# A change to a kernel

A Trainium2 kernel in raw Bass. Each change is traced through the code before it is run; then its result is given, and at the end why.

## The inputs

From the reference program:

~~~python
kernel_name = 'mk_cond_resid_d2_seqx_r4_6290b4'
~~~

The reference program's inputs, by name, type and shape:

~~~text
x: float32 [8, 256, 1024]
itok_B_2_6: int32 [8]
itok_B_0_7: int32 [8]
L0_cond_W_gate: float32 [2752, 1024]
L0_cond_W_up: float32 [2752, 1024]
L0_cond_W_down: float32 [1024, 2752]
L0_cond_A_gate: float32 [1, 16, 16, 1024]
L0_cond_B_gate: float32 [1, 16, 2752, 16]
L0_cond_A_up: float32 [1, 16, 16, 1024]
L0_cond_B_up: float32 [1, 16, 2752, 16]
L0_cond_A_down: float32 [1, 16, 16, 2752]
L0_cond_B_down: float32 [1, 16, 1024, 16]
L1_cond_W: float32 [1024, 1024]
L1_cond_Wr: float32 [8, 1024]
L1_cond_A: float32 [8, 16, 1024]
L1_cond_B: float32 [8, 1024, 16]
~~~

## The kernel

This version passes the check below. Parts that the changes do not touch are left out, as marked.

~~~python
from contextlib import ExitStack
import concourse.bass as bass
from concourse import mybir
P = 128
D = 1024
F = 2752
KT = D // P
FULL = F // P
TAIL = F - FULL * P
FT = FULL + 1
SEQ = 256
NSEQ = 8
HALVES = 2
SEQ_HALF = NSEQ // HALVES
CHUNKS = 2
CH = 2 * SEQ
NT = CHUNKS * CH
RANK = 16
ADAPTERS = 16
EXPERTS = 8
LANG_BIAS = 5.0
SCALING = 2.0
LORA_SCALE = 0.5
GU = 2 * FULL + 1
LB = GU + 1
BLOCKS = (FULL - 1) // 2
G_RANK, G_GATE0, G_BLOCK, PER_BLOCK = 0, 1, 2, 13
G_UP_A, G_GATE_B, G_UP_B, G_GATE_NEXT, G_LDOWN, G_DOWN = 0, 1, 2, 3, 4, 5
G_UP_LAST = G_BLOCK + PER_BLOCK * BLOCKS
G_TAIL = G_UP_LAST + 1
G_LDOWN_LAST = G_TAIL + 1
G_DOWN_LAST = G_LDOWN_LAST + 1
G_ROUTER = G_DOWN_LAST + KT
G_EXPERTS = G_ROUTER + 1
G_LOGITS_T = G_EXPERTS + 1
G_GATES_T = G_LOGITS_T + 1
G_OUT = G_GATES_T + 1
GROUPS = G_OUT + KT
S_GATE0, S_RANK, S_UP0, S_GATE1, S_BLOCK, STAGES_BLOCK = 0, 1, 2, 3, 4, 6
S_DOWN_LAST = S_BLOCK + STAGES_BLOCK * BLOCKS
S_DOWN_TAIL = S_DOWN_LAST + 1
S_BDOWN = S_DOWN_TAIL + 1
S_EXPERTS = S_BDOWN + 2
S_EXPERTS_B = S_EXPERTS + 1
S_OUT = S_EXPERTS_B + 1
STAGES = S_OUT + KT
RING = 3
LOADED = 96
assert STAGES % RING == 0 and LB % 2 == 0
USES = (2 * BLOCKS + 6, 2 * BLOCKS + 6, 5 * BLOCKS + 7, 4 * BLOCKS + 6)
RING4 = (2, 3, 1, 0)
# ... lines 52 to 54 left out
U_TAIL = 2 * BLOCKS + 1
U_ROUTER = 4 * BLOCKS + 2
U_EXPERTS = 2 * BLOCKS + 3
U_LOGITS_T = 2 * BLOCKS + 4
U_GATES_T = 2 * BLOCKS + 5
def last_block(j):
    p = RING4[j % 4]
    return p, FIRST4[p] + j // 4
def out_tile(o):
    p = RING3[o % 3]
    return p, FIRST3[p] + o // 3
ROUTE_STEPS = 11
ALU = mybir.AluOpType
ACT = mybir.ActivationFunctionType
F32 = mybir.dt.float32
F32R = mybir.dt.float32r
I32 = mybir.dt.int32
U32 = mybir.dt.uint32
HI, LO = 0, 1
RANKS_AT = 5
LOW_LAG = 3
LORA_AT = 4
PASSES = ((HI, HI), (HI, LO), (LO, HI))
RANK_PASSES = (HI, LO)
def cond_resid_kernel(nc, x_t, w_gu, w_down, a_gu, b_gu, a_down, b_down, w_out, a_exp, b_exp, w_route,
                      adapter_of, language_of, identity, seq_scale, expert_no, out):
    with ExitStack() as ctx:
        def sb(name, shape, dt=F32):
            return ctx.enter_context(nc.sbuf_tensor(name, shape, dt))
        def sem(name):
            return ctx.enter_context(nc.semaphore(name))
        lb_dram = nc.dram_tensor("lb_dram", (HALVES, LB, 2 * RANK, CHUNKS, P), F32).ap()
        xs = [sb("x_hi", [P, KT, NT], F32R), sb("x_lo", [P, KT, NT], F32R)]
        resid = sb("resid", [P, KT, NT])
        act = sb("act", [P, 2, 2, NT], F32R)
        wd = sb("wd", [P, 2, 2, D], F32R)
        ad = sb("ad", [P, 2, P], F32R)
        wt = sb("wt", [P, 2, 2, KT, P], F32R)
        stage = sb("stage", [P, RING, D])
        lb_raw = sb("lb_raw", [3 * 2 * RANK, 2, CHUNKS, P])
        lbw = sb("lbw", [3 * 2 * RANK, 2, CHUNKS, P], F32R)
        ranks = sb("ranks", [3 * 2 * RANK, CHUNKS, 2, CH], F32R)
        ldown = sb("ldown", [P, CH])
        ad_raw = sb("ad_raw", [P, SEQ_HALF, FT, RANK])
        tmp_s = sb("tmp_s", [P, CHUNKS, CH])
        tmp_p = sb("tmp_p", [P, CHUNKS, CH])
# ... lines 101 to 109 left out
        TT = NT // P
# ... lines 111 to 119 left out
        pair = [ctx.enter_context(nc.psum_tensor(f"pair{i}", [P, CHUNKS, CH], F32)) for i in range(4)]
# ... lines 121 to 126 left out
        x_in = [sem(f"x_in{k}") for k in range(KT)]
        out_stored = [sem(f"out_stored{k}") for k in range(KT)]
        rounded = sem("rounded")
        split = sem("split")
# ... lines 131 to 133 left out
        x_rounded = sem("x_rounded")
        x_split = sem("x_split")
        groups_done = sem("groups_done")
        pair_free = [sem(f"pair_free{i}") for i in range(4)]
# ... lines 138 to 146 left out
        route_rounded = sem("route_rounded")
        route_ready = sem("route_ready")
        lang_ready = sem("lang_ready")
        bias_ready = sem("bias_ready")
# ... lines 151 to 154 left out
        def done(half, group, chunk=1):
            return 2 * GROUPS * half + (2 * GROUPS + 2 * group + chunk + 1)
        def done_last_half(half, group):
            return 2 * GROUPS * half + (2 * group + 2)
        def freed(p, half, use, chunk=1):
            return 2 * USES[p] * half + 2 * use + (chunk + 3)
        def free_for(p, half, use, chunk=1):
            return 2 * USES[p] * half + 2 * use + (chunk + 1)
        block = ctx.enter_context(nc.Block())
        @block.gpsimd
        def _(pool):
            def load_x(half, k):
                if half:
                    pool.wait_ge(out_stored[k], 16 * half)
                pool.dma_start(resid[:, k, :], x_t[half, k]).then_inc(x_in[k], 16)
            def gather_lb(half):
                for s in range(SEQ_HALF):
                    chunk, b = divmod(s, 2)
                    n = half * SEQ_HALF + s
                    a = pool.value_load(adapters[0:1, n:n + 1], min_val=0, max_val=ADAPTERS - 1)
                    src = b_gu[bass.ds(a, 1)].rearrange("o r t f -> (o r) t f")
                    dst = lb_dram[half, :, b * RANK:(b + 1) * RANK, chunk, :].rearrange("t r f -> r t f")
                    pool.dma_start(dst, src).then_inc(lb_gathered, 16)
                pool.wait_ge(lb_gathered, 16 * SEQ_HALF * (half + 1))
            def store_out(half, o):
                p, use = out_tile(o)
                pool.wait_ge(pair_free[p], freed(p, half, use))
                pool.dma_start(out[half, o], resid[:, o, :]).then_inc(out_stored[o], 16)
            for k in range(KT):
                load_x(0, k)
            pool.dma_start(scale_of[:, :], seq_scale).then_inc(const_in, 16)
            pool.dma_start(route_raw[:, :, :], w_route).then_inc(const_in, 16)
            pool.dma_start(lang_i[:, :], language_of.to_broadcast([P, NSEQ])).then_inc(const_in, 16)
            pool.dma_start(expert[:, :], expert_no).then_inc(const_in, 16)
            pool.dma_start(ident[:, :], identity).then_inc(const_in, 16)
            pool.wait_ge(adapters_in, 16)
            pool.wait_ge(x_in[KT // 2], 16)
            gather_lb(0)
            gather_lb(1)
            pool.wait_ge(const_in, 16 * 5)
            nc.gpsimd.tensor_copy(lang[:, :], lang_i[:, :]).then_inc(lang_ready, 1)
            pool.wait_ge(lang_ready, 1)
            for n in range(NSEQ):
                last = nc.gpsimd.tensor_scalar(lang_bias[:, n, :], expert[:, :], lang[:, n:n + 1], LANG_BIAS,
                                               ALU.is_equal, ALU.mult)
            last.then_inc(bias_ready, 1)
            nc.gpsimd.tensor_copy(route_w[:, :, HI, :], route_raw[:, :, :]).then_inc(route_rounded, 1)
            pool.wait_ge(route_rounded, 1)
            nc.gpsimd.tensor_tensor(route_w[:, :, LO, :], route_raw[:, :, :], route_w[:, :, HI, :].bitcast(F32), ALU.subtract
                                    ).then_inc(route_ready, 1)
            for o in range(KT - 1):
                store_out(0, o)
                if o >= 2:
                    load_x(1, o - 2)
            load_x(1, KT - 3)
            load_x(1, KT - 2)
            store_out(0, KT - 1)
            load_x(1, KT - 1)
            for o in range(KT):
                store_out(1, o)
            for k in range(KT):
                pool.wait_ge(out_stored[k], 16 * HALVES)
        @block.sync
        def _(sp):
            sp.dma_start(adapters[:, :], adapter_of).then_inc(adapters_in, 16)
            with sp.Fori(0, HALVES) as half:
                stage0 = STAGES * half
                def slot_free(n):
                    sp.wait_ge(split, n + 1)
                def adapter(s):
                    return sp.value_load(adapters[0:1, bass.ds(SEQ_HALF * half + s, 1)],
                                         min_val=0, max_val=ADAPTERS - 1)
                def load(k, base, src):
                    slot_free(base + k)
                    sp.dma_start(stage[:, k % RING, :], src).then_inc(stage_in[k % RING], LOADED)
                def load_lb(e):
                    sp.wait_ge(lb_split, LB * half + e + 1)
                    return e
                def lb_dmas(slot, e):
                    for part in range(3):
                        rows = slice(part * 2 * RANK, (part + 1) * 2 * RANK)
                        sp.dma_start(lb_raw[rows, slot, :, :],
                                     lb_dram[bass.ds(half, 1), bass.ds(e, 1)].rearrange("a b r c f -> (a b r) c f")
                                     ).then_inc(lb_in[slot], 16)
                def one(t, n):
                    return t[bass.ds(n, 1)].rearrange("o p n -> (o p) n")
                load(S_GATE0, stage0, w_gu[0])
                sp.wait_ge(adapters_in, 16)
                of = [adapter(s) for s in range(SEQ_HALF)]
                slot_free(stage0 + S_RANK)
                for s in range(SEQ_HALF):
                    sp.dma_start(stage[:, S_RANK, s * 256:(s + 1) * 256], one(a_gu, of[s])
                                 ).then_inc(stage_in[S_RANK], 32 if s % 2 else 16)
                load(S_UP0, stage0, w_gu[1])
                for s in range(SEQ_HALF):
                    sp.dma_start(ad_raw[:, s, :, :].rearrange("p t r -> p (t r)"), one(a_down, of[s])
                                 ).then_inc(ad_in, 16)
                sp.wait_ge(lb_gathered, 16 * SEQ_HALF * half + 16 * SEQ_HALF)
                for e in range(3):
                    load_lb(e)
                    lb_dmas(e % 2, e)
                    if e == 1:
                        load(S_GATE1, stage0, w_gu[2])
                with sp.Fori(0, BLOCKS) as blk:
                    base = stage0 + STAGES_BLOCK * blk
                    tile = 4 * blk
                    load(S_BLOCK + 0, base, one(w_down, 2 * blk))
                    load(S_BLOCK + 1, base, one(w_gu, tile + 3))
                    load_lb(tile + 3)
# ... lines 264 to 278 left out
                for chunk in range(CHUNKS):
                    n = S_BDOWN + chunk
                    slot_free(stage0 + n)
                    for b in range(2):
                        for part in range(3):
                            row = part * 2 * RANK + b * RANK
                            sp.dma_start(stage[row:row + RANK, n % RING, :], one(b_down, of[2 * chunk + b])
                                         ).then_inc(stage_in[n % RING], 16)
                load(S_EXPERTS, stage0, a_exp)
                load(S_EXPERTS_B, stage0, b_exp)
                for o in range(KT):
                    load(S_OUT + o, stage0, w_out[o])
        @block.tensor
        def _(pe):
            pe.sem_inc(groups_done, 2 * GROUPS)
            pe.sem_inc(xs_free, KT - 1)
            with pe.Fori(0, HALVES) as half:
                def stages_ready(n):
                    pe.wait_ge(split, STAGES * half + n + (RING + 1))
                def banks_free(p, use):
                    pe.wait_ge(pair_free[p], free_for(p, half, use))
                def columns(chunk):
                    return slice(chunk * CH, (chunk + 1) * CH)
                def width_pass(p, slot, k, w, a, start=False, stop=False):
                    for chunk in range(CHUNKS):
                        mm = nc.tensor.matmul(pair[p][:, chunk, :], wt[:, slot, w, k, :], xs[a][:, k, columns(chunk)],
                                              start=start, stop=stop)
                        if stop:
                            mm.then_inc(groups_done, 1)
                    return mm
                def width_product(p, use, slot, stop, also_wait=None):
                    banks_free(p, use)
                    for k in range(KT):
                        if also_wait and k == KT // 2:
                            also_wait()
                        for w, a in PASSES:
                            width_pass(p, slot, k, w, a, start=(k == 0 and (w, a) == (HI, HI)),
                                       stop=(stop and k == KT - 1 and w == LO))
                def lora_tile(p, e, slot, side, last=True):
                    pe.wait_ge(lb_split, LB * half + e + 3)
                    for chunk in range(CHUNKS):
                        mm = nc.tensor.matmul(pair[p][:, chunk, :], lbw[:, slot, chunk, :],
                                              ranks[:, chunk, side, :], start=False, stop=last)
                        if last:
                            mm.then_inc(groups_done, 1)
                def gate_or_up(p, use, n, e, side):
                    stages_ready(n)
                    width_product(p, use, 1 - side, stop=False)
                    lora_tile(p, e, side, side)
                def down_product(p, h, t, tail, stop):
                    if not tail:
                        parts = [(wd[:, t, w, h * P:(h + 1) * P], act[:, t, a]) for w, a in PASSES]
                    else:
                        parts = [(wd[:, t, HI, h * P:(h + 1) * P], act[:, t, HI]),
                                 (wd[0:TAIL, t, LO, h * P:(h + 1) * P], act[0:TAIL, t, HI])]
                    for i, (weights, values) in enumerate(parts):
                        for chunk in range(CHUNKS):
                            last = stop and i == len(parts) - 1
                            mm = nc.tensor.matmul(pair[p][:, chunk, :], weights, values[:, columns(chunk)],
                                                  start=(t == 0 and i == 0), stop=last)
                            if last:
                                mm.then_inc(groups_done, 1)
                def lora_down(p, t, tail):
                    for a in RANK_PASSES[:1 if tail else 2]:
                        for chunk in range(CHUNKS):
                            last = t == 1 and (tail or a == LO)
                            mm = nc.tensor.matmul(pair[p][:, chunk, :], ad[:, t, :], act[:, t, a, columns(chunk)],
                                                  start=(t == 0 and a == HI), stop=last)
                            if last:
                                mm.then_inc(groups_done, 1)
                rank_w = wt[:, 0, :, :, :].rearrange("p c k m -> p (c k) m")
                def rank_pass(k, a):
                    for chunk in range(CHUNKS):
                        mm = nc.tensor.matmul(pair[2][:, chunk, :], rank_w[:, chunk * KT + k, :],
                                              xs[a][:, k, columns(chunk)],
                                              start=(k == 0 and a == HI), stop=(k == KT - 1 and a == LO))
                        if k == KT - 1 and a == LO:
                            mm.then_inc(groups_done, 1)
                def gate0_pass(k, w):
                    if w == HI:
                        pe.wait_ge(x_rounded, 2 * KT * half + k + 1)
                    elif k == 0:
                        stages_ready(S_GATE0)
                    width_pass(0, 1, k, w, HI, start=(k == 0 and w == HI))
                pe.wait_ge(rounded, STAGES * half + S_GATE0 + 1)
                banks_free(0, 0)
                for k in range(KT - 1):
                    gate0_pass(k, HI)
                    if k == RANKS_AT:
                        stages_ready(S_RANK)
                        banks_free(2, 0)
                    if k >= RANKS_AT:
                        rank_pass(k - RANKS_AT, HI)
                    if k >= LOW_LAG:
                        gate0_pass(k - LOW_LAG, LO)
                for k in range(KT - 1 - LOW_LAG, KT - 1):
                    gate0_pass(k, LO)
                for k in range(KT - 1 - RANKS_AT, KT - 1):
                    rank_pass(k, HI)
                for k in range(KT - 1):
                    pe.wait_ge(x_split, 2 * KT * half + k + 1)
                    rank_pass(k, LO)
                gate0_pass(KT - 1, HI)
                gate0_pass(KT - 1, LO)
                rank_pass(KT - 1, HI)
                pe.wait_ge(x_split, 2 * KT * half + KT)
                rank_pass(KT - 1, LO)
                for k in range(KT):
                    width_pass(0, 1, k, HI, LO)
                stages_ready(S_UP0)
                banks_free(1, 0)
                for k in range(KT):
                    if k == LORA_AT:
                        pe.wait_ge(lora_split, 4 * half + 2)
                        lora_tile(0, 0, 0, 0)
                    for w, a in PASSES:
                        width_pass(1, 0, k, w, a, start=(k == 0 and (w, a) == (HI, HI)))
                lora_tile(1, 1, 1, 1)
                with pe.Fori(0, BLOCKS) as blk:
                    st = STAGES_BLOCK * blk
                    gate_or_up(0, 2 * blk + 1, S_GATE1 + st, 4 * blk + 2, 0)
                    gate_or_up(1, 2 * blk + 1, S_BLOCK + 1 + st, 4 * blk + 3, 1)
                    gate_or_up(0, 2 * blk + 2, S_BLOCK + 2 + st, 4 * blk + 4, 0)
                    stages_ready(S_BLOCK + 3 + st)
                    pe.wait_ge(act_split, 4 * (BLOCKS + 1) * half + 4 * blk + 4)
                    for g in range(1 + KT):
                        p, use = (2, 5 * blk + 1 + g // 2) if g % 2 == 0 else (3, 4 * blk + g // 2)
                        banks_free(p, use)
                        for t in range(2):
                            if g == 0:
# ... lines 409 to 411 left out
                    gate_or_up(1, 2 * blk + 2, S_BLOCK + 4 + st, 4 * blk + 5, 1)
                stages_ready(S_DOWN_LAST - 1)
                width_product(0, U_TAIL, 1, stop=False)
                lora_tile(0, LB - 2, 0, 0, last=False)
                lora_tile(0, LB - 1, 1, 1)
                b_down_w = wt[0:3 * 2 * RANK, 1, :, :, :].rearrange("p c k m -> p c (k m)")
                def last_first(j):
                    p, use = last_block(j)
                    banks_free(p, use)
                    if j == 0:
                        lora_down(p, 0, tail=False)
                    else:
                        down_product(p, j - 1, 0, tail=False, stop=False)
                def last_second(j):
                    p, _ = last_block(j)
                    if j == 0:
                        lora_down(p, 1, tail=True)
                    else:
                        down_product(p, j - 1, 1, tail=True, stop=False)
                def last_lora(j):
                    p, _ = last_block(j)
                    for chunk in range(CHUNKS):
                        nc.tensor.matmul(pair[p][:, chunk, :], b_down_w[:, chunk, (j - 1) * P:j * P],
                                         ranks[:, chunk, 0, :], start=False, stop=True).then_inc(groups_done, 1)
                stages_ready(S_DOWN_LAST)
                pe.wait_ge(act_split, 4 * (BLOCKS + 1) * half + 4 * BLOCKS + 2)
                for j in range(4):
                    last_first(j)
                stages_ready(S_DOWN_TAIL)
                pe.wait_ge(act_split, 4 * (BLOCKS + 1) * half + 4 * BLOCKS + 4)
                for j in range(4):
                    last_second(j)
                last_first(4)
                last_second(4)
                stages_ready(S_BDOWN + 1)
                pe.wait_ge(lora_split, 4 * half + 4)
                for j in range(1, 5):
                    last_lora(j)
                for j in range(5, KT + 1):
                    last_first(j)
                    last_second(j)
                    last_lora(j)
                pe.wait_ge(route_ready, 1)
                banks_free(3, U_ROUTER)
                for a, there in ((HI, x_rounded), (LO, x_split)):
                    for k in range(KT):
                        pe.wait_ge(there, 2 * KT * half + KT + k + 1)
                        for chunk in range(CHUNKS):
                            last = k == KT - 1 and a == LO
# ... lines 461 to 467 left out
                def before_transposes():
                    pe.wait_ge(pair_free[3], freed(3, half, U_ROUTER))
                    banks_free(0, U_LOGITS_T)
                width_product(1, U_EXPERTS, 0, stop=True, also_wait=before_transposes)
# ... lines 472 to 478 left out
                def out_main(o):
                    p, use = out_tile(o)
                    stages_ready(S_OUT + o)
                    width_product(p, use, (o + 1) % 2, stop=False)
                def out_lora(o):
                    p, use = out_tile(o)
                    if o == 0:
                        pe.wait_ge(hg_split, 2 * half + 2)
                    if o == KT - 1:
                        banks_free(p, use)
# ... lines 489 to 496 left out
                out_main(0)
                pe.wait_ge(route_step, ROUTE_STEPS * half + ROUTE_STEPS)
                banks_free(0, U_GATES_T)
                for chunk in range(CHUNKS):
# ... lines 501 to 523 left out
        def _(sc):
            def copy(dst, src, **kw):
                return nc.scalar.activation(dst, src, ACT.Copy, **kw)
            sc.sem_inc(pair_free[0], 2)
            with sc.Fori(0, HALVES) as half:
                stage0 = STAGES * half
                def arrived(k, base):
                    h, blk = base
                    sc.wait_ge(stage_in[k % RING],
                               LOADED * (STAGES // RING) * h + LOADED * (STAGES_BLOCK // RING) * blk
                               + LOADED * (k // RING + 1))
                def round_wt(k, blk, slot, free_at):
                    sc.wait_ge(groups_done, free_at)
                    arrived(k, (half, blk))
                    copy(wt[:, slot, HI, :, :].rearrange("p k m -> p (k m)"), stage[:, k % RING, :]
                         ).then_inc(rounded, 1)
                def round_lb(slot, e, in_count):
                    sc.wait_ge(lb_in[slot], in_count)
                    copy(lbw[:, slot, :, :], lb_raw[:, slot, :, :]).then_inc(lb_rounded, 1)
                def lb_count(e_half, blk=0):
                    return 48 * (LB // 2) * half + 48 * 2 * blk + 48 * (e_half // 2 + 1)
                def round_wd(k, blk, t, free_at, tile):
                    sc.wait_ge(groups_done, free_at)
                    arrived(k, (half, blk))
                    copy(wd[:, t, HI, :], stage[:, k % RING, :])
                    sc.wait_ge(ad_in, 64 * half + 64)
                    copy(ad[:, t, :].rearrange("p (c a b r) -> p c a b r", c=CHUNKS, a=2, b=2)[:, :, HI, :, :],
                         ad_raw[:, :, bass.ds(tile, 1), :].rearrange("p (c b) o r -> p c b (o r)", c=CHUNKS)
                         ).then_inc(rounded, 1)
                def silu(group, use, s_free):
                    for chunk in range(CHUNKS):
                        sc.wait_ge(groups_done, done(half, group, chunk))
                        sc.wait_ge(pair_free[1], free_for(1, half, s_free, chunk))
                        nc.scalar.activation(tmp_s[:, chunk, :], pair[0][:, chunk, :], ACT.Silu
                                             ).then_inc(pair_free[0], 1)
                def round_act(t, up_use):
                    for chunk in range(CHUNKS):
                        sc.wait_ge(pair_free[1], freed(1, half, up_use, chunk))
                        copy(act[:, t, HI, chunk * CH:(chunk + 1) * CH], tmp_p[:, chunk, :]
                             ).then_inc(act_rounded, 1)
                def round_x(k):
                    if k < KT - 1:
                        sc.wait_ge(xs_free, (KT - 1) * half + k + 1)
                    sc.wait_ge(x_in[k], 16 * half + 16)
                    copy(xs[HI][:, k, :], resid[:, k, :]).then_inc(x_rounded, 1)
                round_wt(S_GATE0, 0, 1, done_last_half(half, G_OUT + KT - 2))
                for k in range(RANKS_AT - 1):
                    round_x(k)
                sc.wait_ge(groups_done, done_last_half(half, G_OUT + KT - 1))
                arrived(S_RANK, (half, 0))
                rank_w = wt[:, 0, :, :, :].rearrange("p c k (a g b r) -> p c k a g b r", a=2, g=2, b=2)
                raw = stage[:, S_RANK, :].rearrange("p (c b k g r) -> p c b k g r", c=CHUNKS, b=2, k=KT, g=2)
                for chunk in range(CHUNKS):
                    for b in range(2):
                        last = copy(rank_w[:, chunk, :, HI, :, b, :], raw[:, chunk, b, :, :, :])
                last.then_inc(rounded, 1)
                for k in range(RANKS_AT - 1, KT):
                    round_x(k)
                round_wt(S_UP0, 0, 0, done(half, G_RANK))
                sc.wait_ge(const_in, 16 * 5)
                for chunk in range(CHUNKS):
                    sc.wait_ge(groups_done, done(half, G_RANK, chunk))
                    for b in range(2):
                        cols = slice(b * SEQ, (b + 1) * SEQ)
                        last = copy(tmp_s[0:64, chunk, cols], pair[2][64:128, chunk, cols],
                                    scale=scale_of[64:128, b:b + 1])
                    last.then_inc(lora_lo, 1)
                for chunk in range(CHUNKS):
                    sc.wait_ge(pair_free[2], freed(2, half, 0, chunk))
                    copy(ranks[0:32, chunk, 0, :], tmp_p[0:32, chunk, :]).then_inc(lora_rounded, 1)
                    copy(ranks[64:96, chunk, 0, :], tmp_p[0:32, chunk, :]).then_inc(lora_rounded, 1)
                round_lb(0, 0, lb_count(0))
# ... lines 596 to 631 left out
                for chunk in range(CHUNKS):
                    arrived(S_BDOWN + chunk, (half, 0))
                    copy(b_down_w[:, chunk, :], stage[0:3 * 2 * RANK, (S_BDOWN + chunk) % RING, :]
                         ).then_inc(rounded, 1)
                for chunk in range(CHUNKS):
                    rows, low = slice(64 * chunk, 64 * chunk + 32), slice(64 * chunk + 32, 64 * chunk + 64)
# ... lines 638 to 654 left out
                arrived(S_EXPERTS_B, (half, 0))
                copy(wd[:, 0, HI, :], stage[:, S_EXPERTS_B % RING, :]).then_inc(rounded, 1)
                round_wt(S_OUT, 0, 1, done(half, G_DOWN_LAST + KT - 1))
                for chunk in range(CHUNKS):
# ... lines 659 to 678 left out
        def _(dve):
            def rest(dst, whole, high):
                return nc.vector.tensor_tensor(dst, whole, high.bitcast(F32), ALU.subtract)
            dve.sem_inc(split, RING)
# ... lines 683 to 685 left out
            with dve.Fori(0, HALVES) as half:
                stage0 = STAGES * half
                def rounded_by(n):
                    return STAGES * half + n + 1
                def rest_wt(k, n, slot):
                    dve.wait_ge(rounded, rounded_by(n))
                    rest(wt[:, slot, LO, :, :].rearrange("p k m -> p (k m)"), stage[:, k % RING, :],
                         wt[:, slot, HI, :, :].rearrange("p k m -> p (k m)")).then_inc(split, 1)
                def rest_lb(slot, e):
                    rows = slice(4 * RANK, 6 * RANK)
                    dve.wait_ge(lb_rounded, LB * half + e + 1)
                    rest(lbw[rows, slot, :, :], lb_raw[rows, slot, :, :], lbw[rows, slot, :, :]
                         ).then_inc(lb_split, 1)
                def rest_wd(k, n, t, tile):
                    dve.wait_ge(rounded, rounded_by(n))
                    rest(wd[:, t, LO, :], stage[:, k % RING, :], wd[:, t, HI, :])
                    by_part = ad[:, t, :].rearrange("p (c a b r) -> p c a b r", c=CHUNKS, a=2, b=2)
                    rest(by_part[:, :, LO, :, :],
                         ad_raw[:, :, bass.ds(tile, 1), :].rearrange("p (c b) o r -> p c b (o r)", c=CHUNKS),
                         by_part[:, :, HI, :, :]).then_inc(split, 1)
                def product(group, gate_use):
                    for chunk in range(CHUNKS):
                        dve.wait_ge(pair_free[0], freed(0, half, gate_use, chunk))
                        dve.wait_ge(groups_done, done(half, group, chunk))
                        nc.vector.tensor_tensor(tmp_p[:, chunk, :], tmp_s[:, chunk, :], pair[1][:, chunk, :],
                                                ALU.mult).then_inc(pair_free[1], 1)
                def rest_act(t, n):
                    for chunk in range(CHUNKS):
                        cols = slice(chunk * CH, (chunk + 1) * CH)
                        dve.wait_ge(act_rounded, 4 * (BLOCKS + 1) * half + 2 * n + chunk + 1)
                        rest(act[:, t, LO, cols], tmp_p[:, chunk, :], act[:, t, HI, cols]).then_inc(act_split, 1)
                def add_down(p, group, h):
                    for chunk in range(CHUNKS):
                        cols = slice(chunk * CH, (chunk + 1) * CH)
                        dve.wait_ge(groups_done, done(half, group, chunk))
                        nc.vector.tensor_tensor(resid[:, h, cols], resid[:, h, cols], pair[p][:, chunk, :],
                                                ALU.add).then_inc(pair_free[p], 1)
                def add_ldown(group):
                    for chunk in range(CHUNKS):
                        rows = slice(64 * chunk, 64 * chunk + 64)
                        dve.wait_ge(groups_done, done(half, group, chunk))
                        nc.vector.tensor_tensor(ldown[rows, :], ldown[rows, :], pair[2][rows, chunk, :],
                                                ALU.add).then_inc(pair_free[2], 1)
                def rest_x(n):
                    k = n % KT
                    dve.wait_ge(x_rounded, 2 * KT * half + n + 1)
                    rest(xs[LO][:, k, :], resid[:, k, :], xs[HI][:, k, :]).then_inc(x_split, 1)
                rest_wt(S_GATE0, S_GATE0, 1)
                dve.wait_ge(rounded, rounded_by(S_RANK))
                rank_w = wt[:, 0, :, :, :].rearrange("p c k (a g b r) -> p c k a g b r", a=2, g=2, b=2)
                raw = stage[:, S_RANK, :].rearrange("p (c b k g r) -> p c b k g r", c=CHUNKS, b=2, k=KT, g=2)
                for chunk in range(CHUNKS):
                    for b in range(2):
                        last = rest(rank_w[:, chunk, :, LO, :, b, :], raw[:, chunk, b, :, :, :],
                                    rank_w[:, chunk, :, HI, :, b, :])
                last.then_inc(split, 1)
                for k in range(KT):
                    rest_x(k)
                nc.vector.memset(ldown[:, :], 0.0).then_inc(ldown_cleared, 1)
                rest_wt(S_UP0, S_UP0, 0)
                for chunk in range(CHUNKS):
                    dve.wait_ge(lora_lo, 4 * half + chunk + 1)
                    dve.wait_ge(groups_done, done(half, G_RANK, chunk))
                    for b in range(2):
                        cols = slice(b * SEQ, (b + 1) * SEQ)
                        last = nc.vector.scalar_tensor_tensor(
                            out=tmp_p[0:64, chunk, cols], in0=pair[2][0:64, chunk, cols], scalar=scale_of[0:64, b:b + 1],
                            in1=tmp_s[0:64, chunk, cols], op0=ALU.mult, op1=ALU.add)
                    last.then_inc(pair_free[2], 1)
                for chunk in range(CHUNKS):
                    dve.wait_ge(pair_free[2], freed(2, half, 0, chunk))
                    nc.vector.tensor_copy(ranks[32:64, chunk, 1, :], tmp_p[32:64, chunk, :]).then_inc(lora_up_rounded, 1)
                    nc.vector.tensor_copy(ranks[64:96, chunk, 1, :], tmp_p[32:64, chunk, :])
                    dve.wait_ge(lora_rounded, 8 * half + 2 * chunk + 1)
                    rest(ranks[32:64, chunk, 0, :], tmp_p[0:32, chunk, :], ranks[0:32, chunk, 0, :])
                    dve.wait_ge(lora_rounded, 8 * half + 2 * chunk + 2)
                    dve.wait_ge(lora_up_rounded, 2 * half + chunk + 1)
                    rest(ranks[0:32, chunk, 1, :], tmp_p[32:64, chunk, :], ranks[32:64, chunk, 1, :]
                         ).then_inc(lora_split, 1)
                rest_lb(0, 0)
# ... lines 766 to 794 left out
                rest_act(0, 2 * BLOCKS)
                rest_lb(1, LB - 1)
                rest_wd(S_DOWN_TAIL, S_DOWN_TAIL, 1, FULL)
                for chunk in range(CHUNKS):
                    dve.wait_ge(pair_free[0], freed(0, half, U_TAIL, chunk))
                    nc.vector.tensor_tensor(tmp_p[0:TAIL, chunk, :], tmp_s[0:TAIL, chunk, :],
                                            tmp_p[0:TAIL, chunk, :], ALU.mult).then_inc(tail_product, 1)
                for chunk in range(CHUNKS):
                    cols = slice(chunk * CH, (chunk + 1) * CH)
                    dve.wait_ge(act_rounded, 4 * (BLOCKS + 1) * half + 4 * BLOCKS + 2 + chunk + 1)
                    rest(act[TAIL:2 * TAIL, 1, HI, cols], tmp_p[0:TAIL, chunk, :], act[0:TAIL, 1, HI, cols]
                         ).then_inc(act_split, 1)
                dve.wait_ge(pair_free[2], free_for(2, half, FIRST4[2]))
                dve.wait_ge(pair_free[3], free_for(3, half, FIRST4[3]))
                add_ldown(G_LDOWN_LAST)
                b_down_w = wt[4 * RANK:6 * RANK, 1, :, :, :].rearrange("p c k m -> p c (k m)")
                for chunk in range(CHUNKS):
                    n = S_BDOWN + chunk
                    dve.wait_ge(rounded, rounded_by(n))
                    rest(b_down_w[:, chunk, :], stage[4 * RANK:6 * RANK, n % RING, :], b_down_w[:, chunk, :]
                         ).then_inc(split, 1)
                for chunk in range(CHUNKS):
                    rows = slice(64 * chunk, 64 * chunk + 32)
                    dve.wait_ge(lora_lo, 4 * half + 2 + chunk + 1)
                    for b in range(2):
                        cols = slice(b * SEQ, (b + 1) * SEQ)
                        last = nc.vector.scalar_tensor_tensor(
                            out=tmp_p[rows, chunk, cols], in0=ldown[rows, cols], scalar=scale_of[rows, b:b + 1],
                            in1=tmp_s[rows, chunk, cols], op0=ALU.mult, op1=ALU.add)
                    last.then_inc(lora_sum, 1)
                for chunk in range(CHUNKS):
                    rows = slice(64 * chunk, 64 * chunk + 32)
                    dve.wait_ge(lora_rounded, 8 * half + 4 + 2 * chunk + 2)
                    rest(ranks[32:64, chunk, 0, :], tmp_p[rows, chunk, :], ranks[rows, chunk, 0, :]
                         ).then_inc(lora_split, 1)
                for h in range(KT):
                    add_down(last_block(h + 1)[0], G_DOWN_LAST + h, h)
                    if h:
                        rest_x(KT + h - 1)
                rest_x(2 * KT - 1)
                rest_wt(S_EXPERTS, S_EXPERTS, 0)
                dve.wait_ge(rounded, rounded_by(S_EXPERTS_B))
                rest(wd[:, 0, LO, :], stage[:, S_EXPERTS_B % RING, :], wd[:, 0, HI, :]).then_inc(split, 1)
                rest_wt(S_OUT, S_OUT, 1)
                rest_wt(S_OUT + 1, S_OUT + 1, 0)
                def link(instruction, step):
                    instruction.then_inc(route_step, 1)
                    if step < ROUTE_STEPS:
                        dve.wait_ge(route_step, ROUTE_STEPS * half + step)
                def over(ap, n):
                    return ap.unsqueeze(ap.ndim).to_broadcast(list(ap.shape) + [n])
                dve.wait_ge(bias_ready, 1)
                dve.wait_ge(pair_free[0], freed(0, half, U_LOGITS_T))
                link(nc.vector.tensor_tensor(logits[:, :, :], logits2[:, :, HI, :], logits2[:, :, LO, :], ALU.add), 1)
                for t in range(TT // SEQ_HALF):
                    by_seq = logits[:, :, :].rearrange("p (s t) e -> p s t e", t=TT // SEQ_HALF)[:, :, t, :]
# ... lines 851 to 856 left out
                link(last, 3)
                nc.vector.tensor_tensor(odds[:, 0, :], best[:, :, 1], highest[:, :], ALU.subtract
                                        ).then_inc(route_step, 1)
                for t in range(TT):
# ... lines 861 to 878 left out
                link(nc.vector.tensor_tensor(
                    tmp_p[:, :, :].rearrange("p c n -> p (c n)").rearrange("p (n r) -> p n r", r=RANK),
                    over(by_token[:, 0, :], RANK), over(by_token[:, 1, :], RANK), ALU.add), 11)
                for chunk in range(CHUNKS):
                    dve.wait_ge(pair_free[0], freed(0, half, U_GATES_T, chunk))
                    nc.vector.tensor_tensor(tmp_p[:, chunk, :], tmp_s[:, chunk, :], pair[1][:, chunk, :],
                                            ALU.mult).then_inc(pair_free[1], 1)
                for chunk in range(CHUNKS):
                    cols = slice(chunk * CH, (chunk + 1) * CH)
                    dve.wait_ge(hg_rounded, 2 * half + chunk + 1)
                    rest(act[:, 0, LO, cols], tmp_p[:, chunk, :], act[:, 0, HI, cols]).then_inc(hg_split, 1)
                rest_wt(S_OUT + 2, S_OUT + 2, 1)
                for o in range(KT):
# ... lines 892 to 894 left out
_OUT = (HALVES, KT, P, NT)
def kernel(**inputs):
# ... lines 897 to 900 left out
    def width_tiles(w):
        return np.ascontiguousarray(w.reshape(-1, P, KT, P).transpose(0, 3, 2, 1)).reshape(-1, P, D)
# ... lines 903 to 921 left out
    arrays = {
# ... lines 923 to 937 left out
        "expert_no": np.tile(np.arange(EXPERTS, dtype=np.float32), (P, 1)),
# ... lines 939 to 941 left out
    args = [nc.dram_tensor(n, a.shape, mybir.dt.from_np(a.dtype), kind="ExternalInput").ap() for n, a in arrays.items()]
    args.append(nc.dram_tensor("out", _OUT, F32, kind="ExternalOutput").ap())
# ... lines 944 to 947 left out
~~~

## The check

Each version is built for the chip and then run in the instruction-level simulator with its race detector on. The run must end, and the outputs must be finite and agree with the reference within bounds. A version can fail by a data race, a semaphore race, a deadlock, NaN or inf, wrong values, a read of memory that it has not written, or a refusal by the build. The simulator fills memory that was never written with NaN and refuses most reads of bytes that still belong to an earlier tile. The race detector takes semaphore waits and drains, with what follows from them, as order. Queue order serves between TensorE's matmuls and transposes, except in the row-tile case below; on another engine it does not order a compute instruction's write after an earlier compute instruction's read, whatever the distance. It also counts as data races, when nothing orders them, two engines on one PSUM bank and 32-partition quadrant, reads included; two matmuls from different row tiles of one tiling mode into one bank and quadrant; and two Pool instructions in which different Q7 cores both read or both write the same 16 partitions, the cores being counted from each operand's start partition. A wait on an engine's compute instruction covers its earlier compute instructions. Most reads of SBUF or PSUM bytes last written under another tensor's name are refused, padding included.

## Change 1, to the kernel above

~~~diff
--- before.py
+++ after.py
@@ -72,6 +72,7 @@
 U32 = mybir.dt.uint32
 HI, LO = 0, 1
 RANKS_AT = 5
+EARLY = 2
 LOW_LAG = 3
 LORA_AT = 4
 PASSES = ((HI, HI), (HI, LO), (LO, HI))
@@ -180,6 +181,16 @@
                 p, use = out_tile(o)
                 pool.wait_ge(pair_free[p], freed(p, half, use))
                 pool.dma_start(out[half, o], resid[:, o, :]).then_inc(out_stored[o], 16)
+            def split_b_down(half):
+                low_rows = slice(4 * RANK, 6 * RANK)
+                b_down_w = wt[low_rows, 1, :, :, :].rearrange("p c k m -> p c (k m)")
+                for chunk in range(CHUNKS):
+                    n = S_BDOWN + chunk
+                    pool.wait_ge(rounded, STAGES * half + n + 1)
+                    if chunk == 0:
+                        pool.wait_ge(split, STAGES * half + n + RING)
+                    nc.gpsimd.tensor_tensor(b_down_w[:, chunk, :], stage[low_rows, n % RING, :],
+                                            b_down_w[:, chunk, :].bitcast(F32), ALU.subtract).then_inc(split, 1)
             for k in range(KT):
                 load_x(0, k)
             pool.dma_start(scale_of[:, :], seq_scale).then_inc(const_in, 16)
@@ -202,6 +213,7 @@
             pool.wait_ge(route_rounded, 1)
             nc.gpsimd.tensor_tensor(route_w[:, :, LO, :], route_raw[:, :, :], route_w[:, :, HI, :].bitcast(F32), ALU.subtract
                                     ).then_inc(route_ready, 1)
+            split_b_down(0)
             for o in range(KT - 1):
                 store_out(0, o)
                 if o >= 2:
@@ -210,6 +222,7 @@
             load_x(1, KT - 2)
             store_out(0, KT - 1)
             load_x(1, KT - 1)
+            split_b_down(1)
             for o in range(KT):
                 store_out(1, o)
             for k in range(KT):
@@ -245,6 +258,7 @@
                 for s in range(SEQ_HALF):
                     sp.dma_start(stage[:, S_RANK, s * 256:(s + 1) * 256], one(a_gu, of[s])
                                  ).then_inc(stage_in[S_RANK], 32 if s % 2 else 16)
+                sp.wait_ge(x_in[KT - 3], 16 * half + 16)
                 load(S_UP0, stage0, w_gu[1])
                 for s in range(SEQ_HALF):
                     sp.dma_start(ad_raw[:, s, :, :].rearrange("p t r -> p (t r)"), one(a_down, of[s])
@@ -364,16 +378,16 @@
                 banks_free(0, 0)
                 for k in range(KT - 1):
                     gate0_pass(k, HI)
-                    if k == RANKS_AT:
-                        stages_ready(S_RANK)
-                        banks_free(2, 0)
-                    if k >= RANKS_AT:
-                        rank_pass(k - RANKS_AT, HI)
                     if k >= LOW_LAG:
                         gate0_pass(k - LOW_LAG, LO)
+                    if k > LOW_LAG and k - LOW_LAG - 1 < EARLY:
+                        pe.wait_ge(x_split, 2 * KT * half + k - LOW_LAG)
+                        width_pass(0, 1, k - LOW_LAG - 1, HI, LO)
                 for k in range(KT - 1 - LOW_LAG, KT - 1):
                     gate0_pass(k, LO)
-                for k in range(KT - 1 - RANKS_AT, KT - 1):
+                stages_ready(S_RANK)
+                banks_free(2, 0)
+                for k in range(KT - 1):
                     rank_pass(k, HI)
                 for k in range(KT - 1):
                     pe.wait_ge(x_split, 2 * KT * half + k + 1)
@@ -383,7 +397,7 @@
                 rank_pass(KT - 1, HI)
                 pe.wait_ge(x_split, 2 * KT * half + KT)
                 rank_pass(KT - 1, LO)
-                for k in range(KT):
+                for k in range(EARLY, KT):
                     width_pass(0, 1, k, HI, LO)
                 stages_ready(S_UP0)
                 banks_free(1, 0)
@@ -566,8 +580,9 @@
                         sc.wait_ge(xs_free, (KT - 1) * half + k + 1)
                     sc.wait_ge(x_in[k], 16 * half + 16)
                     copy(xs[HI][:, k, :], resid[:, k, :]).then_inc(x_rounded, 1)
+                round_x(0)
                 round_wt(S_GATE0, 0, 1, done_last_half(half, G_OUT + KT - 2))
-                for k in range(RANKS_AT - 1):
+                for k in range(1, RANKS_AT):
                     round_x(k)
                 sc.wait_ge(groups_done, done_last_half(half, G_OUT + KT - 1))
                 arrived(S_RANK, (half, 0))
@@ -577,7 +592,7 @@
                     for b in range(2):
                         last = copy(rank_w[:, chunk, :, HI, :, b, :], raw[:, chunk, b, :, :, :])
                 last.then_inc(rounded, 1)
-                for k in range(RANKS_AT - 1, KT):
+                for k in range(RANKS_AT, KT):
                     round_x(k)
                 round_wt(S_UP0, 0, 0, done(half, G_RANK))
                 sc.wait_ge(const_in, 16 * 5)
@@ -731,6 +746,8 @@
                     dve.wait_ge(x_rounded, 2 * KT * half + n + 1)
                     rest(xs[LO][:, k, :], resid[:, k, :], xs[HI][:, k, :]).then_inc(x_split, 1)
                 rest_wt(S_GATE0, S_GATE0, 1)
+                for k in range(EARLY):
+                    rest_x(k)
                 dve.wait_ge(rounded, rounded_by(S_RANK))
                 rank_w = wt[:, 0, :, :, :].rearrange("p c k (a g b r) -> p c k a g b r", a=2, g=2, b=2)
                 raw = stage[:, S_RANK, :].rearrange("p (c b k g r) -> p c b k g r", c=CHUNKS, b=2, k=KT, g=2)
@@ -739,7 +756,7 @@
                         last = rest(rank_w[:, chunk, :, LO, :, b, :], raw[:, chunk, b, :, :, :],
                                     rank_w[:, chunk, :, HI, :, b, :])
                 last.then_inc(split, 1)
-                for k in range(KT):
+                for k in range(EARLY, KT):
                     rest_x(k)
                 nc.vector.memset(ldown[:, :], 0.0).then_inc(ldown_cleared, 1)
                 rest_wt(S_UP0, S_UP0, 0)
@@ -807,12 +824,6 @@
                 dve.wait_ge(pair_free[2], free_for(2, half, FIRST4[2]))
                 dve.wait_ge(pair_free[3], free_for(3, half, FIRST4[3]))
                 add_ldown(G_LDOWN_LAST)
-                b_down_w = wt[4 * RANK:6 * RANK, 1, :, :, :].rearrange("p c k m -> p c (k m)")
-                for chunk in range(CHUNKS):
-                    n = S_BDOWN + chunk
-                    dve.wait_ge(rounded, rounded_by(n))
-                    rest(b_down_w[:, chunk, :], stage[4 * RANK:6 * RANK, n % RING, :], b_down_w[:, chunk, :]
-                         ).then_inc(split, 1)
                 for chunk in range(CHUNKS):
                     rows = slice(64 * chunk, 64 * chunk + 32)
                     dve.wait_ge(lora_lo, 4 * half + 2 + chunk + 1)
@@ -829,9 +840,11 @@
                          ).then_inc(lora_split, 1)
                 for h in range(KT):
                     add_down(last_block(h + 1)[0], G_DOWN_LAST + h, h)
-                    if h:
-                        rest_x(KT + h - 1)
-                rest_x(2 * KT - 1)
+                    if h >= 3:
+                        rest_x(KT + h - 3)
+                for h in range(KT - 3, KT):
+                    rest_x(KT + h)
+                dve.wait_ge(split, STAGES * half + S_EXPERTS + RING)
                 rest_wt(S_EXPERTS, S_EXPERTS, 0)
                 dve.wait_ge(rounded, rounded_by(S_EXPERTS_B))
                 rest(wd[:, 0, LO, :], stage[:, S_EXPERTS_B % RING, :], wd[:, 0, HI, :]).then_inc(split, 1)
~~~

### Trace

1. The hunks, in order.
- `EARLY = 2`: a new constant.
- `split_b_down` on GpSimd: subtracts on partitions 64..95 of `wt` slot 1 and `stage`; waits on `rounded` and `split`; increments `split`.
- `split_b_down(0)` is called before the first `store_out`, `split_b_down(1)` after `load_x(1, KT - 1)`.
- Sync: a new wait on `x_in[5]` before the `S_UP0` load.
- TensorE: two `width_pass(0, 1, k, HI, LO)` move early under `x_split` waits; rank passes follow the gate loop; `pair[0]`, `pair[2]`.
- TensorE: the late `HI, LO` loop starts at `EARLY`.
- ScalarE: `round_x(0)` moves ahead of `round_wt(S_GATE0, ...)`; `round_x(4)` moves ahead of the rank copies.
- VectorE: `rest_x(0)`, `rest_x(1)` move ahead of the rank remainder.
- VectorE: the `b_down_w` remainder goes, with its two `rounded` waits and two `split` increments.
- VectorE: `rest_x(KT + h)` lags three tiles; a new `split` wait precedes `rest_wt(S_EXPERTS, ...)`.

2. Constants. FULL = 21, BLOCKS = 10, S_DOWN_LAST = 64, S_DOWN_TAIL = 65, S_BDOWN = 66, S_EXPERTS = 68, S_OUT = 70, STAGES = 78, which 3 divides. `split` starts at 3, so stage n of half h leaves it at 78h + n + 4.

3. Is `split` still one ordered chain with two producers? Half 0: GpSimd waits `split` ≥ 66 + 3 = 69, the value that `rest_wd(S_DOWN_TAIL, ...)` sets for stage 65. Its two increments give 70 and 71. VectorE waits `split` ≥ 68 + 3 = 71 before `rest_wt(S_EXPERTS, ...)`, which gives 72. Half 1 runs 147, 148, 149, 150. TensorE's `stages_ready(S_BDOWN + 1)` asks for 67 + 4 = 71, both GpSimd instructions. Sync's `slot_free(69)` asks for 70 before refilling slot 0, the slot of stage 66. Chunk 1 has no wait on chunk 0's increment. The Trainium skill, page "GPSIMD Engine Reference", has each core finish its share of one instruction before the next, and completion needs all cores; both instructions cover the same partitions, so 70 belongs to chunk 0. The counts agree.

4. Are the GpSimd operands legal and written? All three lie in SBUF and start at partition 64 with 32 partitions. The form, an F32R output with a `.bitcast(F32)` input, is that of the `route_w` subtraction, except that output and second input are the same bytes, element for element. ScalarE's `copy(b_down_w[:, chunk, :], stage[0:96, ...])` writes those bytes of `wt` and raises `rounded` to 67, then 68; GpSimd waits for 67 and 68. `arrived(...)` orders the DMA before that copy.

5. Do the two GpSimd instructions meet the different-cores rule? Counted from the start partition, the first two cores touch partitions 64..95, whereas full-width Pool instructions such as the `route_w` subtraction touch them with cores 4 and 5. Half 0's first subtraction waits on `rounded` ≥ 67, which follows TensorE work but not `route_ready`, first awaited at the router, later. These instructions share no bytes: `route_w`, `route_raw` and `lang_bias` against `wt` and `stage`. Between chunk 0 and chunk 1 the cores are the same and the bytes disjoint. No conflict on common bytes is found; a reading by partitions alone remains a small risk.

6. Can the new waits deadlock? `split_b_down(0)` needs only constants and half 0's `x` loads, all issued earlier. `split_b_down(1)` follows all stores of half 0 and all loads of half 1. Sync's `x_in[5]` ≥ 32 needs `out_stored[5]`, which depends on half 0 alone. VectorE's `add_down` needs `last_lora`, which needs `split` ≥ 71, which GpSimd supplies without waiting for that `add_down`. The lagged `rest_x` calls give n = 8..12 in the loop and 13..15 after it, the same order; TensorE needs them only at the router. No cycle appears.

7. TensorE's early passes. At k = 4 it waits `x_split` ≥ 16h + 1 and reads `xs[LO][:, 0, :]`; at k = 5 it waits 16h + 2 and reads tile 1; at k = 6 the test 2 < 2 fails. `start=True` came at k = 0, so both accumulate into `pair[0]`. With the late loop over 2..7 each tile is added once. Rank passes cover k = 0..6 HI after `stages_ready(S_RANK)` and `banks_free(2, 0)`; `x_rounded` ≥ 16h + 7 has been awaited by then. The sums are unchanged.

8. Does `round_x(0)` of half 1 overwrite `xs[HI][:, 0, :]` too early? It loses the wait `done_last_half(half, G_OUT + KT - 2)`. It keeps `xs_free` ≥ 7 + 0 + 1 = 8 and `x_in[0]` ≥ 32. The last output product reads every `xs` tile, so `xs_free` is what guards it. Its increments are in lines left out; the printed lines show 7 counts a half for k = 0..6. The dropped wait covered group 6 only, not the reads of the last output product, so `xs_free` already had to guard tile 0. For `round_x(4)`, formerly behind the wait on group 7, the guard is now `xs_free` ≥ 12, the same rule as for k = 1..3.

9. Does `rest_x(0)` of half 1 overwrite `xs[LO][:, 0, :]` too early? Before, it stood behind `rounded_by(S_RANK)`, whose copies follow `sc.wait_ge(groups_done, done_last_half(half, G_OUT + KT - 1))`, covering every TensorE read of half 0. In the printed lines, `rest_x(0)` and `rest_x(1)` now follow only `rounded` ≥ 79 (group 6 done) and `x_rounded` ≥ 17, 18 (`xs_free` ≥ 8, 9). On those lines the question is whether count k + 1 of `xs_free` follows the LO read of tile k in the last output product. `width_pass` returns `mm`, and `out_lora` has a separate `if o == KT - 1: banks_free(p, use)`, so the last tile is treated apart. That code is left out and the order of its passes cannot be read.

10. What the printed lines say on step 9. In `PASSES` each k reads `xs[HI]`, `xs[LO]`, `xs[HI]`; in that order the last HI read of tile k follows its LO read, and matmuls complete in program order, so an increment that frees HI also frees LO. The printed router code, however, loops with `a` outermost, and the passing code had no need for `xs_free` to cover LO reads. Both arrangements fit the passing kernel; the printed `width_product` uses `PASSES` order.

11. Remaining places. Writes to `wt` slot 1 after GpSimd's: `round_wt(S_OUT, 0, 1, done(half, G_DOWN_LAST + KT - 1))` follows `last_lora`, hence `split` ≥ 71. GpSimd's write over TensorE's earlier reads of slot 1 follows ScalarE's copy to the same bytes. `rest_x` reads `resid[:, k, :]` after ScalarE's `x_in[k]` wait, through `x_rounded`. No memory is added.

12. Weighing. No printed line yields a certain fault: semaphore counts, sums and wait graph close. The riskiest new access is `rest_x(0)` and `rest_x(1)` writing `xs[LO]` in half 1; it is closed by `sc.wait_ge(xs_free, (KT - 1) * half + k + 1)` through `x_rounded`, provided that count follows the LO reads. A data race there is the likeliest failure, a semaphore race on `split` the next. The forecast is a pass.

Verdict before the run: it passes the check (chance of passing: 62 in 100).

### Result

The version failed with a data race.

~~~text
RaceCondition: Serialization hazard (Pool instruction with Q7 core 4 reading SBUF partitions 64-79 then Pool instruction with Q7 core 0 reading SBUF partitions 64-79): the earlier instruction is Pool instruction #37 and engine Pool is only synchronized with Pool instructions through #36 when the current instruction issues; two Q7 cores both reading, or both writing, the same 16 SBUF partitions at the same time can corrupt data and hang the Pool engine (seen on trn2 hardware). Make the Pool engine wait for the earlier instruction's completion before it issues the current one.
Earlier instruction:
I-194 :  PL TensorTensor wait:S[route_rounded]>=1 out=[dt.float32r@route_w_set+8:[[128, 128], [16, 8], [1, 8]]] in=[dt.float32@route_raw_set:[[64, 128], [1, 64]], dt.float32@route_w_set:[[128, 128], [16, 8], [1, 8]]] op=AluOpType.subtract  update:S[route_ready]++1
Current instruction:
I-197 :  PL TensorTensor wait:S[split]>=69 out=[dt.float32r@wt_set+264192:[[4096, 32], [1, 1024]]] in=[dt.float32@stage_set+196608:[[3072, 32], [1, 1024]], dt.float32@wt_set+264192:[[4096, 32], [1, 1024]]] op=AluOpType.subtract  update:S[split]++1
~~~

## Trying a fix

Step 5 names this fault. Instruction #37 is the `route_w` subtraction, core 4 on partitions 64-79; the current one is `split_b_down(0)` chunk 0, core 0. Pool's waits reach only #36. `pool.wait_ge(route_ready, 1)` before the call covers #37; later Pool computes share start partition 64.

~~~diff
--- before.py
+++ after.py
@@ -214,4 +214,5 @@
             nc.gpsimd.tensor_tensor(route_w[:, :, LO, :], route_raw[:, :, :], route_w[:, :, HI, :].bitcast(F32), ALU.subtract
                                     ).then_inc(route_ready, 1)
+            pool.wait_ge(route_ready, 1)
             split_b_down(0)
             for o in range(KT - 1):
~~~

The wait completes instruction #37 before either subtraction on partitions 64..95 issues, for cores 4 and 5 alike, and half 1 inherits that order. `route_ready` rises once, from Pool itself and without the new code, so no deadlock or count change follows. The remaining risk is a second fault: half 1's early `rest_x(0)` and `rest_x(1)` write `xs[LO]` under `xs_free`, whose increments are left out. That risk is moderate, so a pass is likelier. Chance of passing: 73 in 100.

The patched version passed the check.

The run confirms the cure, though the patched version was not run on a chip. The wait is a real order and gives up no part of the change; `split_b_down(0)` already waits for `rounded` ≥ 67. No other printed Pool pair needs mending. The forecast says of `xs_free` "whose increments are left out"; one is printed, `pe.sem_inc(xs_free, KT - 1)`. Step 8 says the same and is wrong in the same way; the increments that would settle the early `rest_x` calls are in left-out lines. No run tested the early `rest_x` calls alone.

## Why change 1 failed

The rule comes from the check's description: two Pool instructions in which different Q7 cores both read, or both write, the same 16 partitions must be ordered, whatever bytes they touch. Before the change, all printed Pool compute instructions started at partition 0, so the cores matched. The Trainium skill, page "GPSIMD Engine Reference", agrees that consecutive Pool instructions are no barrier between cores. This kernel was not run on a chip.

The trace in hindsight. Step 5 found the pair and the missing order, then closed with "These instructions share no bytes" and "a reading by partitions alone remains a small risk". It assumed that the rule needs common bytes, whereas the check states it by partitions. No printed line orders `split_b_down(0)` after the instruction that raises `route_ready`, and the message bears that out: Pool is synchronized only through #36. Step 12 left it out of the ranking. Step 6 is also too narrow where it says that `split_b_down(0)` "needs only constants and half 0's `x` loads": Sync also waits on `lb_gathered`, which `gather_lb(0)` raises. That call too comes earlier, so no deadlock follows.

Step 3's reason, that each core finishes its share of one instruction before the next and that completion needs all cores, is what the cited page says; its counts are right. Step 12's two named risks, `xs[LO]` in half 1 and the `split` chain, stand unchanged in the patched version and were not reported; that settles nothing about the chip.

To carry over. When a change adds a GpSimd compute instruction whose operands start at a different partition from those of earlier GpSimd instructions, check that a wait or an explicit drain covers the earlier ones wherever different cores would both read, or both write, the same partitions. The check counts the overlap by groups of 16 partitions, so disjoint bytes do not close it.
